# A change to a kernel

A Trainium2 kernel in raw Bass. Each change is traced through the code before it is run; then its result is given, and at the end why.

## The inputs

From the reference program:

~~~python
kernel_name = 'mk_conv_preact_d1_conv_nhwc768_04c878'
_drawn_inputs = setup_inputs
def setup_inputs(seed: int = 0):
    np.random.seed(seed)
    _w = jnp.asarray
    def _rec_inputs():
        import jax
        import jax.numpy as jnp
        _gk = jax.random.key(seed)
        x = -0.0001538 + 1 * jax.random.normal(jax.random.fold_in(_gk, 1), (8, 32, 32, 768), jnp.float32)
        return x
    x = _rec_inputs()
    def _L0_conv_setup():
        import jax, jax.numpy as jnp
        import numpy as np
        NUM_HEADS = 12
        DIM = 768
        HEAD_DIM = DIM // NUM_HEADS
        SCALE = HEAD_DIM ** (-0.5)
        def _rot_half(t):
            d = t.shape[-1] // 2
            return jnp.concatenate([-t[..., d:], t[..., :d]], axis=-1)
        def _apply_rope_cat(t, rope):
            sin, cos = jnp.split(rope, 2, axis=-1)
            return t * cos + _rot_half(t) * sin
        key = jax.random.key(seed)
        ks = jax.random.split(key, 6)
        B, H, W = (8, 32, 32)
        x = jax.random.normal(ks[0], (B, H, W, DIM), dtype=jnp.float32)
        rope = jax.random.normal(ks[1], (H * W, 2 * HEAD_DIM), dtype=jnp.float32)
        qkv_w = jax.random.normal(ks[2], (DIM, 3 * DIM), dtype=jnp.float32) * DIM ** (-0.5)
        qkv_b = jax.random.normal(ks[3], (3 * DIM,), dtype=jnp.float32) * 0.02
        proj_w = jax.random.normal(ks[4], (DIM, DIM), dtype=jnp.float32) * DIM ** (-0.5)
        proj_b = jax.random.normal(ks[5], (DIM,), dtype=jnp.float32) * 0.02
        return {'x': x, 'rope': rope, 'qkv_w': qkv_w, 'qkv_b': qkv_b, 'proj_w': proj_w, 'proj_b': proj_b}
    _L0_conv_all = _L0_conv_setup()
    _L0_conv_in = {k: v for k, v in _L0_conv_all.items() if k in ('rope', 'qkv_w', 'qkv_b', 'proj_w', 'proj_b', )}
    del _L0_conv_all
    return {
        "x": x,
        "L0_conv_rope": _L0_conv_in["rope"],
        "L0_conv_qkv_w": _L0_conv_in["qkv_w"],
        "L0_conv_qkv_b": _L0_conv_in["qkv_b"],
        "L0_conv_proj_w": _L0_conv_in["proj_w"],
        "L0_conv_proj_b": _L0_conv_in["proj_b"],
    }
def setup_inputs(seed=0):
    import zlib
    import numpy as np
    out = dict(_drawn_inputs(seed))
    spreads = {}
    factors = {'L0_conv_proj_b': 2.98}
    for name, (base, spread) in spreads.items():
        noise = np.random.default_rng([zlib.crc32(name.encode()), seed]).standard_normal(out[name].shape)
        drawn = base * np.exp(spread * noise) if base else spread * noise
        out[name] = jnp.asarray(drawn.astype(out[name].dtype))
    for name, factor in factors.items():
        out[name] = (out[name] * factor).astype(out[name].dtype)
    return out
~~~

## The kernel

This version passes the check below. Parts that the changes do not touch are left out, as marked.

~~~python
from contextlib import ExitStack
import concourse.bass as bass
from concourse import mybir
B, N, C, H = 8, 1024, 768, 12
D = C // H
P = 128
CT = C // P
PAIRS = H // 2
GROUP = C // 32
GROUP_P = GROUP // CT
Q = 512
KT = N // P
STEPS = 2 * 2 * (KT // 2)
UNITS = 4
EPS = 1e-5
SCALE = float(D) ** -0.5
WSLOTS = PAIRS + 2
PROD = 3 * CT
MID, LAST, FINAL = "mid", "last", "final"
X_JOBS = [("tr", 1), ("q", 0), ("q", 1), ("k", 0), ("k", 1), ("v", 0), ("v", 1), ("tr", 0)]
X_FIRST = 7
V_PLAN = {8: [("v", 0, 5)], 9: [("v", 0, 5)], 10: [("v", 0, 5)], 11: [("v", 0, 3), ("v", 1, 2)],
          12: [("v", 1, 5)], 13: [("v", 1, 5)], 14: [("v", 1, 6)]}
X_PLAN = {
    MID: {0: [("q", 0, 9)], 1: [("q", 0, 9)], 2: [("q", 1, 9)], 3: [("q", 1, 9)],
          4: [("k", 0, 9)], 5: [("k", 0, 9)], 6: [("k", 1, 9)], 7: [("k", 1, 9)],
          **V_PLAN},
    LAST: {4: [("q", 0, 18)], 5: [("q", 1, 18)], 6: [("k", 0, 18)], 7: [("k", 1, 18)],
           **V_PLAN},
    FINAL: {},
}
EVAC = {
    MID: {1: ("q", 0), 3: ("q", 1), 5: ("k", 0), 7: ("k", 1), 11: ("v", 0), 14: ("v", 1)},
    LAST: {4: ("q", 0), 5: ("q", 1), 6: ("k", 0), 7: ("k", 1), 11: ("v", 0), 14: ("v", 1)},
    FINAL: {},
}
def mx(head, half, lo, hi, nxt=False):
    return [("max", head, half, i, nxt) for i in range(lo, hi)]
Y_PLAN = {
    0: (mx(0, 1, 0, 2), mx(0, 1, 2, 4)), 1: (mx(0, 1, 4, 6), mx(0, 1, 6, 8)),
    2: ([("row", 0, 1, False)], [("sum", -1)]),
    3: (mx(1, 0, 0, 2), mx(1, 0, 2, 3)), 4: (mx(1, 0, 3, 5), mx(1, 0, 5, 6)),
    5: (mx(1, 0, 6, 7), mx(1, 0, 7, 8)), 6: ([("row", 1, 0, False)], [("sum", 0)]),
    7: (mx(1, 1, 0, 1), mx(1, 1, 1, 3)), 8: (mx(1, 1, 3, 4), mx(1, 1, 4, 5)),
    9: (mx(1, 1, 5, 6), mx(1, 1, 6, 8)), 10: ([("row", 1, 1, False)], [("sum", 1)]),
    12: ([("sum", 2)], []),
    13: (mx(0, 0, 0, 2, True), mx(0, 0, 2, 4, True)),
    14: (mx(0, 0, 4, 6, True), mx(0, 0, 6, 8, True)),
    15: ([("row", 0, 0, True)], []),
}
Y_FIRST = 9
def y_plan(kind):
    keep = lambda jobs: [j for j in jobs if kind != FINAL or j[-1] is not True]
    return {s: (keep(a), keep(b)) for s, (a, b) in Y_PLAN.items()}
def y_index(kind):
    order = [j for s in sorted(Y_PLAN) for part in y_plan(kind)[s] for j in part]
    return {j: n for n, j in enumerate(order)}
Y_JOBS = len(y_index(MID))
Y_LAST = len(y_index(FINAL))
ROW_0 = y_index(MID)[("row", 0, 0, True)]
POOL_SETUP, DVE_SETUP = 6, 8
def ahead(eng, *values):
    for value in values:
        if not isinstance(value, int):
            eng.to_reg(value)
    return values
def each_iteration(eng, body):
    with eng.Fori(0, B - 1) as b:
        with eng.Fori(0, PAIRS - 1) as p:
            body(b * PAIRS + p, b, p, MID)
        body(b * PAIRS + (PAIRS - 1), b, PAIRS - 1, LAST)
    with eng.Fori(0, PAIRS - 1) as p:
        body(p + (B - 1) * PAIRS, B - 1, p, MID)
    body(B * PAIRS - 1, B - 1, PAIRS - 1, FINAL)
def phase1(nc, xT, wqkv, bqkv, ropeT, od, rd):
    fp32, f32r = mybir.dt.float32, mybir.dt.float32r
    ALU, ACT, AX = mybir.AluOpType, mybir.ActivationFunctionType, mybir.AxisListType
    x_v = xT.rearrange("b (p t) n -> b t p n", t=CT)
    w_v = wqkv.rearrange("s o (p t) n -> s o p (t n)", t=CT)
    with ExitStack() as ctx:
        def sb(name, shape, dt=fp32):
            return ctx.enter_context(nc.sbuf_tensor(name, shape, dt))
        def ps(name, shape):
            return ctx.enter_context(nc.psum_tensor(name, shape, fp32))
        def sem(name):
            return ctx.enter_context(nc.semaphore(name))
# ... lines 87 to 93 left out
        rot = sb("rot", [P, N])
        hi = {"q": sb("q_hi", [P, N], f32r), "k": sb("k_hi", [P, N], f32r)}
        lo = {"q": sb("q_lo", [P, N], f32r), "k": sb("k_lo", [P, N], f32r)}
        qa = [sb(f"qa{h}", [P, N], f32r) for h in range(2)]
        qb = [sb(f"qb{h}", [P, N], f32r) for h in range(2)]
# ... lines 99 to 157 left out
        gn_dve, gn_pe, gn_pool = sem("gn_dve"), sem("gn_pe"), sem("gn_pool")
        def x_count(it, job):
            return it * len(X_JOBS) + X_FIRST + X_JOBS.index(job) + 1
        def y_count(it, n):
            return it * Y_JOBS + Y_FIRST + n + 1
        def w_job(it, o):
            return it * 3 + {"k": 4, "v": 5, "q": 6}[o]
        def x_taken(it, job):
            return x_count(it, job) + 1
        def y_taken(it, n):
            return y_count(it, n) + 1
        W_BUF = {"q": 0, "k": 1, "v": 0}
        block = ctx.enter_context(nc.Block())
        @block.sync
        def _(sp):
            def load_w(job, slot, o):
                job, slot = ahead(sp, job, slot)
                if not (isinstance(job, int) and job == 0):
                    sp.wait_ge(wlo_done, job)
                sp.dma_start(w_raw[:], w_v[bass.ds(slot, 1), "qkv".index(o)]).then_inc(w_load, 16)
            def load_norm_tile(b, t):
                b, split = ahead(sp, b, b * CT + (t - 1))
                if t >= 2:
                    sp.wait_ge(xlo_done, split)
                sp.dma_start(xs[:, t % 2, :], x_v[bass.ds(b, 1), t]).then_inc(xn_load[t % 2], 16)
# ... lines 183 to 189 left out
            def spread(split, h):
                sp.wait_ge(qklo_done, split)
                part = slice(h * D, h * D + D)
                for dst, src in ((qa[h][0:D, :], hi["q"]), (qa[h][D:P, :], lo["q"]), (qb[h][0:D, :], hi["q"]),
                                 (ka[h][0:D, :], hi["k"]), (ka[h][D:P, :], hi["k"]), (kb[h][0:D, :], lo["k"])):
                    sp.dma_start(dst.bitcast(fp32), src[part, :].bitcast(fp32)).then_inc(set_load[h], 16)
            def sums_to_columns(it, h, taken):
                lo_rows, taken = ahead(sp, it * 4 + (3 if h == 0 else 1), taken)
                sp.wait_ge(lorow_done, lo_rows)
                sp.wait_ge(y_free, taken)
                sp.dma_start(cols[:, 0, :], rows[0:1, :]).then_inc(cols_load, 16)
                sp.dma_start(cols[:, 1, :], rows[D:D + 1, :]).then_inc(cols_load, 16)
# ... lines 202 to 211 left out
            def store_output(it, h):
                slot, outputs = ahead(sp, it + 1 if h == 0 else it, it * 2 + (3 if h == 0 else 2))
                sp.wait_ge(out_done, outputs)
                sp.dma_start(od[bass.ds(slot, 1), h * D:h * D + D, :],
                             recip_b[h * D:h * D + D, :]).then_inc(od_store, 16)
# ... lines 217 to 236 left out
            def body(it, b, p, kind):
                e = it + 1
                nxt = kind != FINAL
                Y = y_index(kind)
                norm = kind == LAST
                old, split = ahead(sp, it * STEPS + 1, it * 2 + 2)
                sp.wait_ge(st_done, old)
                spread(split, 1)
                if nxt:
                    if not (isinstance(b, int) and b == B - 1):
                        used, normed, nb = ahead(sp, it + CT, b * CT + CT, b + 1)
                        sp.wait_ge(xst_done, used)
                        sp.wait_ge(xlo_done, normed)
                        sp.dma_start(xs[:, 0, :], x_v[bass.ds(nb, 1), bass.ds(p, 1)]).then_inc(xst_load, 16)
                    if norm:
                        used, _ = ahead(sp, it + (CT + 1), w_job(it, "k"))
                        sp.wait_ge(xst_done, used)
                    load_w(w_job(it, "k"), (p + 1) % PAIRS if norm else p + 1, "k")
                if norm:
                    for t in range(CT):
                        load_norm_tile(b + 1, t)
                sums_to_columns(it, 1, y_taken(it, Y[("sum", -1)]))
                if nxt:
                    load_w(w_job(it, "v"), (p + 1) % PAIRS if norm else p + 1, "v")
                if kind == MID:
                    rotate(e, "q")
                spread_reciprocals(it, 1)
                store_output(it, 1)
                if kind == LAST:
                    rotate(e, "q")
                if nxt:
                    load_w(w_job(it, "q"), p + 2, "q")
                    rotate(e, "k")
                sums_to_columns(it, 0, y_taken(it, Y[("sum", 1)]))
                if nxt:
                    old, split = ahead(sp, it * STEPS + (STEPS // 2 + 1), e * 2 + 2)
                    sp.wait_ge(st_done, old)
                    spread(split, 0)
                spread_reciprocals(it, 0)
                store_output(it, 0)
# ... lines 277 to 283 left out
        def _(pool):
# ... lines 285 to 299 left out
            g.affine_select(out=gv, in_=gv, compare_op=ALU.is_ge, fill=0.0, base=GROUP_P - 1,
                            pattern=[[GROUP_P, P // GROUP_P], [0, GROUP_P]],
                            channel_multiplier=-1).then_inc(pool_setup, 1)
            def split_w(job, o, free):
                pool.wait_ge(whi_done, job + 1)
                if free is not None:
                    pool.wait_ge(x_done, free)
                g.tensor_tensor(w_lo[:, W_BUF[o], :], w_raw[:], w_hi[:, W_BUF[o], :],
                                ALU.subtract).then_inc(wlo_done, 1)
            def rope(e, o):
                pool.wait_ge(rot_load[o], e * 64 + 64)
                g.tensor_tensor(raw[o][:], raw[o][:], cos2[:], ALU.mult).then_inc(mul1_done, 1)
                g.tensor_tensor(rot[:], rot[:], sin2[:], ALU.mult).then_inc(mul_done, 1)
            def add_up(it, s, Y):
                u, r = divmod(s, 4)
                if r == 0:
                    return
                pool.wait_ge(hi_done, it * STEPS + s + 1)
                if r == 1:
                    pool.wait_ge(fold_done, it * 4 + u + 1)
                    g.tensor_tensor(acc[:], p_hi[:, 0], p_hi[:, 1], ALU.add).then_inc(acc_done, 1)
                else:
                    pool.wait_ge(acc_done, it * 12 + 3 * u + r + 2)
                    g.tensor_tensor(acc[:], acc[:], p_hi[:, r], ALU.add).then_inc(acc_done, 1)
                if r == 3:
                    pool.wait_ge(acc_done, it * 12 + 3 * u + 6)
                    pool.wait_ge(y_done, y_count(it, Y[("sum", u - 1)]))
                    g.tensor_tensor(acc_sum[:], acc[:, 0], acc[:, 1], ALU.add).then_inc(fold_done, 1)
            def normalise(it, h, folds=None):
                if h == 1:
                    pool.wait_ge(fold_done, folds)
                pool.wait_ge(rb_load, it * 32 + (32 if h == 0 else 16))
                pool.wait_ge(u_free, it * 4 + (3 if h == 0 else 1))
                part = slice(h * D, h * D + D)
                g.tensor_tensor(recip_b[part, :], numer[part, :], recip_b[part, :],
                                ALU.mult).then_inc(out_done, 1)
                if h == 1:
                    pool.wait_ge(out_done, it * 2 + 2)
            def group_rstd(b):
                pool.wait_ge(gn_dve, b * 5 + 5)
                g.tensor_tensor(rstd[:], gvar[:], minus_half[:], ALU.pow).then_inc(gn_pool, 1)
            group_rstd(0)
            split_w(0, "q", None)
            split_w(1, "k", None)
            split_w(2, "v", 2)
            rope(0, "q")
            rope(0, "k")
            split_w(3, "q", 6)
            def body(it, b, p, kind):
                Y = y_index(kind)
                nxt = kind != FINAL
                for s in range(STEPS):
                    if s == 0 and kind == LAST:
                        group_rstd(b + 1)
                    if s + 1 < STEPS:
                        add_up(it, s + 1, Y)
                    if nxt and s == 2:
                        split_w(w_job(it, "k"), "k", it * 8 + 4)
                    if nxt and s == (5 if kind == MID else 7):
                        rope(it + 1, "q")
                    if s == 6:
                        normalise(it, 1, it * 4 + 3)
                        if nxt:
                            split_w(w_job(it, "v"), "v", x_count(it, ("q", 1)))
                    if nxt and s == 9:
                        rope(it + 1, "k")
                    if s == 14:
                        normalise(it, 0)
                    if nxt and s == 15:
                        split_w(w_job(it, "q"), "q", x_count(it, ("v", 1)))
            each_iteration(pool, body)
            normalise(B * PAIRS, 1, B * PAIRS * 4 + 1)
        @block.scalar
        def _(act):
            a = nc.scalar
            def split_w(job, o, free):
                act.wait_ge(w_load, job * 16 + 16)
                if free is not None:
                    act.wait_ge(x_done, free)
                a.copy(w_hi[:, W_BUF[o], :], w_raw[:]).then_inc(whi_done, 1)
            def exps(it, s):
                u, r = divmod(s, 4)
                act.wait_ge(st_done, it * STEPS + s + 2)
                act.wait_ge(pv_done, it * STEPS + s + 1)
                act.wait_ge(acc_done, it * 12 + 3 * u + max(r, 1))
                a.activation(p_hi[:, r], st[:, s % 2], ACT.Exp, scale=SCALE).then_inc(hi_done, 1)
                a.activation(st[:, s % 2], st[:, s % 2], ACT.Exp, scale=SCALE).then_inc(exp_done, 1)
            def evacuate(e, count, o, half):
                act.wait_ge(bias_done, e + 1)
                if o != "v" and half == 0 and not (isinstance(e, int) and e == 0):
                    act.wait_ge(qklo_done, e * 2 + ("qk".index(o) - 1))
                act.wait_ge(x_done, count)
                n = "qkv".index(o)
                a.activation(raw[o][:, half * Q:half * Q + Q], bx[:], ACT.Identity,
                             bias=bias_now[:, n:n + 1]).then_inc(x_free, 1)
            def round_qk(e, o):
                n = "qk".index(o)
                act.wait_ge(add_done, e * 2 + n + 1)
                if not (isinstance(e, int) and e == 0):
                    act.wait_ge(set_load[1], e * 96)
                a.copy(hi[o][:], raw[o][:]).then_inc(qkhi_done, 1)
            def v_hi(e, h, count, free):
                act.wait_ge(x_done, count)
                if free is not None:
                    act.wait_ge(pv_done, free)
                a.copy(vs[h][:, :, D:2 * D], bx[:].rearrange("p (t d) -> p t d", d=D)).then_inc(vhi_done, 1)
            def minus_max_row(e, h, half, count):
                act.wait_ge(y_done, count)
                a.copy(qb[h][D:D + 1, half * Q:half * Q + Q], by[D:D + 1, :]).then_inc(y_free, 1)
            def hi_sum_row(it, u, count):
                act.wait_ge(y_done, count)
                if u == 0:
                    act.wait_ge(cols_load, it * 64 + 32)
                elif u == 2:
                    act.wait_ge(cols_load, it * 64 + 64)
                half = u % 2
                a.copy(rows[0:1, half * Q:half * Q + Q], by[0:1, :]).then_inc(y_free, 1)
            def unit_out(it, u):
                act.wait_ge(pv_done, it * STEPS + 4 * u + 8)
                act.wait_ge(u_free, it * 4 + u + 1)
                a.copy(t1[:], u1[D:P, :]).then_inc(t1_done, 1)
                if u == 0:
                    act.wait_ge(cols_load, it * 64 + 32)
                elif u == 2:
                    act.wait_ge(cols_load, it * 64 + 64)
                half = u % 2
                a.copy(rows[D:D + 1, half * Q:half * Q + Q], u2[D:D + 1, :]).then_inc(lorow_done, 1)
            def round_x(b, t):
                act.wait_ge(xnorm_done, b * CT + t + 1)
                a.copy(xn_hi[:, t, :], xs[:, t % 2, :]).then_inc(xhi_done, 1)
            act.wait_ge(consts_dma, 80)
            act.wait_ge(dve_setup, DVE_SETUP)
            act.wait_ge(pool_setup, POOL_SETUP)
            split_w(0, "q", None)
            for t in range(CT):
                round_x(0, t)
            split_w(1, "k", None)
            evacuate(0, 1, "q", 0)
            evacuate(0, 2, "q", 1)
            split_w(2, "v", 2)
            evacuate(0, 3, "k", 0)
            evacuate(0, 4, "k", 1)
            round_qk(0, "q")
            evacuate(0, 5, "v", 0)
            evacuate(0, 6, "v", 1)
            round_qk(0, "k")
            v_hi(0, 0, 7, None)
            split_w(3, "q", 6)
            minus_max_row(0, 0, 0, Y_FIRST)
            exps(0, 0)
            def body(it, b, p, kind):
                Y = y_index(kind)
                nxt = kind != FINAL
                e = it + 1
                for s in range(STEPS):
                    if s == 0:
                        v_hi(it, 1, x_count(it, ("tr", 1)), it * STEPS + 4)
                    if s < STEPS - 1:
                        exps(it, s + 1)
                    if kind == LAST and 1 <= s <= 3:
                        round_x(b + 1, 2 * (s - 1))
                        round_x(b + 1, 2 * (s - 1) + 1)
                    if s == 2:
                        minus_max_row(it, 0, 1, y_count(it, Y[("row", 0, 1, False)]))
                        hi_sum_row(it, -1, y_count(it, Y[("sum", -1)]))
                    if s == 6:
                        minus_max_row(it, 1, 0, y_count(it, Y[("row", 1, 0, False)]))
                        hi_sum_row(it, 0, y_count(it, Y[("sum", 0)]))
                    if s == 10:
                        minus_max_row(it, 1, 1, y_count(it, Y[("row", 1, 1, False)]))
                        hi_sum_row(it, 1, y_count(it, Y[("sum", 1)]))
                    if s == 12:
                        hi_sum_row(it, 2, y_count(it, Y[("sum", 2)]))
                    if nxt and s == 15:
                        minus_max_row(e, 0, 0, y_count(it, Y[("row", 0, 0, True)]))
                    if s % 4 == 3:
                        unit_out(it, s // 4)
                    if s in EVAC[kind]:
                        o, half = EVAC[kind][s]
                        evacuate(e, x_count(it, (o, half)), o, half)
                    if nxt and s == 2:
                        split_w(w_job(it, "k"), "k", it * 8 + 4)
                    if nxt and s == 6:
                        split_w(w_job(it, "v"), "v", x_count(it, ("q", 1)))
                    if nxt and s == (6 if kind == MID else 8):
                        round_qk(e, "q")
                    if nxt and s == 10:
                        round_qk(e, "k")
                    if nxt and s == 15:
                        exps(it, STEPS)
                        v_hi(e, 0, x_count(it, ("tr", 0)), it * STEPS + 12)
                        split_w(w_job(it, "q"), "q", x_count(it, ("v", 1)))
            each_iteration(act, body)
            hi_sum_row(B * PAIRS, -1, y_count(B * PAIRS - 1, Y_LAST))
        @block.vector
        def _(dve):
            v = nc.vector
            def tile_stats(n, k):
                dve.wait_ge(xst_load, n * 16 + 16)
                v.bn_stats(stats[:, bass.ds(k * 2, 1), :], xs[:, 0, 0:Q])
                v.bn_stats(stats[:, bass.ds(k * 2 + 1, 1), :], xs[:, 0, Q:N]).then_inc(xst_done, 1)
            def group_stats(b, n):
                dve.wait_ge(xst_done, n)
                v.memset(gdev[:], 0.0)
                v.bn_aggr(mv[:], stats[:].rearrange("p k s -> p (k s)")).then_inc(gn_dve, 1)
                dve.wait_ge(gn_pe, b * 2 + 1)
                v.tensor_copy(gmean[:], bx[:, 0:1]).then_inc(gn_dve, 1)
                dve.wait_ge(gn_dve, b * 5 + 2)
                v.tensor_tensor(gdev[:, 0:1], mv[:, 0:1], gmean[:], ALU.subtract).then_inc(gn_dve, 1)
                dve.wait_ge(gn_dve, b * 5 + 3)
                v.scalar_tensor_tensor(gdev[:, 1:2], gdev[:, 0:1], gdev[:, 0:1], mv[:, 1:2],
                                       ALU.mult, ALU.add).then_inc(gn_dve, 1)
                dve.wait_ge(gn_pe, b * 2 + 2)
                v.tensor_scalar(gvar[:], bx[:, 2:3], EPS, None, ALU.add).then_inc(gn_dve, 1)
                dve.wait_ge(gn_pool, b + 1)
            def norm_tile(b, t):
                dve.wait_ge(xn_load[t % 2], b * 48 + 16 * (t // 2) + 16)
                v.tensor_scalar(xs[:, t % 2, :], xs[:, t % 2, :], gmean[:], rstd[:],
                                ALU.subtract, ALU.mult).then_inc(xnorm_done, 1)
            def x_lo(b, t):
                dve.wait_ge(xhi_done, b * CT + t + 1)
                v.tensor_tensor(xn_lo[:, t, :], xs[:, t % 2, :], xn_hi[:, t, :],
                                ALU.subtract).then_inc(xlo_done, 1)
            def pair_bias(pair):
                v.tensor_copy(bias_now[:], bias[:, bass.ds(pair, 1), :]).then_inc(bias_done, 1)
            def p_low(it, s):
                dve.wait_ge(exp_done, it * STEPS + s + 1)
                dve.wait_ge(pv_done, it * STEPS + s + 3)
                v.tensor_tensor(p_lo[:, s % 2], st[:, s % 2], p_hi[:, s % 4],
                                ALU.subtract).then_inc(lo_done, 1)
            def rope_add(e, o):
                n = "qk".index(o)
                dve.wait_ge(mul1_done, e * 2 + n + 1)
                dve.wait_ge(mul_done, e * 2 + n + 1)
                v.tensor_tensor(raw[o][:], raw[o][:], rot[:], ALU.add).then_inc(add_done, 1)
            def qk_lo(e, o):
                n = "qk".index(o)
                dve.wait_ge(qkhi_done, e * 2 + n + 1)
                v.tensor_tensor(lo[o][:], raw[o][:], hi[o][:], ALU.subtract).then_inc(qklo_done, 1)
            def v_lo(e, h):
                dve.wait_ge(vhi_done, e * 2 + h + 1)
                v.tensor_tensor(vs[h][:, :, 0:D], bx[:].rearrange("p (t d) -> p t d", d=D),
                                vs[h][:, :, D:2 * D], ALU.subtract).then_inc(x_free, 1)
            def maximum(count, i):
                dve.wait_ge(y_done, count)
                v.tensor_reduce(maxes[:, i // 2, i % 2:i % 2 + 1], by[:], AX.X, ALU.max,
                                negate=True).then_inc(y_free, 1)
                if i == 7:
                    dve.wait_ge(y_free, count + 1)
                    v.tensor_tensor(neg_m[:], maxes[:, :, 0], maxes[:, :, 1], ALU.min).then_inc(negm_done, 1)
            def unit_sum(it, u):
                h, half = divmod(u, 2)
                dve.wait_ge(t1_done, it * 4 + u + 1)
                v.tensor_tensor(t1[:], u1[0:D, :], t1[:], ALU.add).then_inc(t2_done, 1)
                dve.wait_ge(t2_done, it * 4 + u + 1)
                if u == 0:
                    dve.wait_ge(out_done, it * 2 + 1)
                elif u == 2:
                    dve.wait_ge(out_done, it * 2 + 2)
                v.tensor_tensor(numer[h * D:h * D + D, half * Q:half * Q + Q], u2[0:D, :], t1[:],
                                ALU.add).then_inc(u_free, 1)
            def reciprocals(it, h):
                n = it * 2 + (2 if h == 0 else 1)
                dve.wait_ge(cols_load, it * 64 + (64 if h == 0 else 32))
                v.tensor_tensor(cols[:, 0, :], cols[:, 0, :], cols[:, 1, :], ALU.add).then_inc(colsum_done, 1)
                dve.wait_ge(colsum_done, n)
                v.reciprocal(cols_inv[:], cols[:, 0, :]).then_inc(recip_done, 1)
# ... lines 567 to 584 left out
            for t in range(CT):
                tile_stats(t, t)
            group_stats(0, CT)
            for t in range(CT):
                norm_tile(0, t)
                if t >= 1:
                    x_lo(0, t - 1)
            x_lo(0, CT - 1)
            rope_add(0, "q")
            qk_lo(0, "q")
            rope_add(0, "k")
            qk_lo(0, "k")
            v_lo(0, 0)
            for i in range(8):
                maximum(i + 1, i)
            p_low(0, 0)
            def body(it, b, p, kind):
                Y, plan = y_index(kind), y_plan(kind)
                nxt = kind != FINAL
                e = it + 1
                def maxima(jobs):
                    for j in jobs:
                        if j[0] == "max":
                            maximum(y_count(it, Y[j]), j[3])
                for s in range(STEPS):
                    before, after = plan.get(s, ([], []))
                    if s == 0:
                        v_lo(it, 1)
                        if nxt:
                            pair_bias(p + 1 if kind == MID else 0)
                        if kind == LAST:
                            tile_stats(it + CT, CT - 1)
                    maxima(before)
                    if s < STEPS - 1 or nxt:
                        p_low(it, s + 1)
                    maxima(after)
                    if kind == LAST and s == 0:
                        group_stats(b + 1, it + (CT + 1))
                    if kind == LAST and 1 <= s <= 3:
                        for t in (2 * s - 2, 2 * s - 1):
                            norm_tile(b + 1, t)
                        for t in (2 * s - 2, 2 * s - 1):
                            x_lo(b + 1, t)
                    if s == 4:
                        reciprocals(it, 1)
                    if nxt and s == (6 if kind == MID else 8):
                        rope_add(e, "q")
                        qk_lo(e, "q")
                    if kind == MID and s == 8 and not (isinstance(b, int) and b == B - 1):
                        tile_stats(it + CT, p)
                    if nxt and s == 10:
                        rope_add(e, "k")
                        qk_lo(e, "k")
                    if s == 12:
                        reciprocals(it, 0)
                    if s % 4 == 3:
                        unit_sum(it, s // 4)
                    if nxt and s == 15:
                        v_lo(e, 0)
            each_iteration(dve, body)
            reciprocals(B * PAIRS, 1)
        @block.tensor
        def _(pe):
            t_ = nc.tensor
            def project(e, o, half, first, last, xc, w):
                for i in range(first, last):
                    t, kind = divmod(i, 3)
                    if i == 0:
                        pe.wait_ge(x_free, xc)
                        pe.wait_ge(wlo_done, w + 1)
                    wt, xt = ((w_hi, xn_hi), (w_hi, xn_lo), (w_lo, xn_hi))[kind]
                    m = t_.matmul(bx[:], wt[:, W_BUF[o], t * P:t * P + P], xt[:, t, half * Q:half * Q + Q],
                                  start=i == 0, stop=i == PROD - 1)
                    if i == PROD - 1:
                        m.then_inc(x_done, 1)
            def transpose_v(h, xc):
                pe.wait_ge(x_free, xc)
                part = slice(h * D, h * D + D)
                t_.matmul(bx[:, 0:D], raw["v"][part, 0:P], ident[part, part], start=True, stop=True)
                for t in range(1, KT):
                    m = t_.transpose(bx[:, t * D:t * D + D], raw["v"][part, t * P:t * P + P], ident[part, part])
                m.then_inc(x_done, 1)
            def group_mean(b, xc):
                if xc is not None:
                    pe.wait_ge(x_free, xc)
                pe.wait_ge(gn_dve, b * 5 + 1)
                t_.matmul(bx[:, 0:1], group[:], mv[:, 0:1], start=True, stop=True).then_inc(gn_pe, 1)
                pe.wait_ge(gn_dve, b * 5 + 4)
                t_.matmul(bx[:, 2:3], group[:], gdev[:, 1:2], start=True, stop=True).then_inc(gn_pe, 1)
            def scores(it, s):
                h, half, kp = s // 8 % 2, s // 4 % 2, s % 4
                if s % 4 == 0:
                    pe.wait_ge(set_load[h], (it + s // STEPS) * 96 + 96)
                    if s % STEPS == 0:
                        pe.wait_ge(y_free, y_taken(it + s // STEPS - 1, ROW_0))
                    else:
                        pe.wait_ge(y_free, y_taken(it, y_index(MID)[("row", h, half, False)]))
                pe.wait_ge(lo_done, it * STEPS + s + 1)
                for j in range(2):
                    key = slice((2 * kp + j) * P, (2 * kp + j) * P + P)
                    qs = slice(half * Q, half * Q + Q)
                    t_.matmul(st[:, s % 2, j, :], ka[h][:, key], qa[h][:, qs], start=True, stop=False)
                    m = t_.matmul(st[:, s % 2, j, :], kb[h][0:D + 1, key], qb[h][0:D + 1, qs],
                                  start=False, stop=True)
                m.then_inc(st_done, 1)
            def values(it, s):
                u, kp = divmod(s, 4)
                h = u // 2
                if kp == 0:
                    if u == 0:
                        pe.wait_ge(x_free, x_taken(it - 1, ("tr", 0)))
                    elif u == 2:
                        pe.wait_ge(x_free, x_taken(it, ("tr", 1)))
                    pe.wait_ge(u_free, it * 4 + u + 1)
                    pe.wait_ge(lorow_done, it * 4 + u + 1)
                pe.wait_ge(hi_done, it * STEPS + s + 1)
                for j in range(2):
                    t_.matmul(u1[:], vs[h][:, 2 * kp + j, 0:2 * D], p_hi[:, s % 4, j, :],
                              start=kp == 0 and j == 0, stop=kp == 3 and j == 1)
                pe.wait_ge(lo_done, it * STEPS + s + 3)
                for j in range(2):
                    m = t_.matmul(u2[:], vs[h][:, 2 * kp + j, D:3 * D], p_lo[:, s % 2, j, :],
                                  start=kp == 0 and j == 0, stop=kp == 3 and j == 1)
                m.then_inc(pv_done, 1)
            def y_job(it, e, j, count):
                pe.wait_ge(y_free, count)
                if j[0] == "max":
                    _, h, half, i, _ = j
                    if i == 0 and half == 0:
                        pe.wait_ge(set_load[h], e * 96 + 96)
                    qt, kh = half * 4 + i // 2, i % 2
                    m = t_.matmul(by[:], qa[h][:, qt * P:qt * P + P], ka[h][:, kh * Q:kh * Q + Q],
                                  start=True, stop=True)
                elif j[0] == "row":
                    _, h, half, _ = j
                    pe.wait_ge(negm_done, e * 4 + 2 * h + half + 1)
                    for i in range(4):
                        m = t_.matmul(by[:, i * P:i * P + P], neg_m[:, i:i + 1].to_broadcast([P, P]),
                                      ident_r[:], start=True, stop=True)
                else:
                    pe.wait_ge(fold_done, it * 4 + j[1] + 2)
                    m = t_.matmul(by[:], ones[:], acc_sum[:], start=True, stop=True)
                m.then_inc(y_done, 1)
            pe.wait_ge(dve_setup, DVE_SETUP)
            pe.wait_ge(pool_setup, POOL_SETUP)
            group_mean(0, None)
            pe.wait_ge(xlo_done, CT)
            for n, (o, half) in enumerate([("q", 0), ("q", 1), ("k", 0), ("k", 1), ("v", 0), ("v", 1)]):
                project(0, o, half, 0, PROD, n + 1, n // 2)
            transpose_v(0, X_FIRST)
            for i in range(8):
                y_job(0, 0, ("max", 0, 0, i, False), i + 1)
            y_job(0, 0, ("row", 0, 0, False), Y_FIRST)
            scores(0, 0)
            def body(it, b, p, kind):
                Y, plan = y_index(kind), y_plan(kind)
                e = it + 1
                done = {}
                def projections(s, part, parts):
                    todo = [(o, half) for o, half, n in X_PLAN[kind].get(s, []) for _ in range(n)]
                    for o, half in todo[len(todo) * part // parts:len(todo) * (part + 1) // parts]:
                        i = done.get((o, half), 0)
                        if kind == LAST and (o, half, i) == ("q", 0, 0):
                            pe.wait_ge(xlo_done, b * CT + 2 * CT)
                        w = it * 3 + {"q": 3, "k": 4, "v": 5}[o]
                        project(e, o, half, i, i + 1, x_count(it, (o, half)), w)
                        done[(o, half)] = i + 1
                def y_jobs(jobs):
                    for j in jobs:
                        y_job(it, e if j[-1] is True else it, j, y_count(it, Y[j]))
                for s in range(STEPS):
                    before, after = plan.get(s, ([], []))
                    if s == 0:
                        transpose_v(1, x_count(it, ("tr", 1)))
                    if s < STEPS - 1:
                        scores(it, s + 1)
                    y_jobs(before[:1])
                    projections(s, 0, 2)
                    y_jobs(before[1:])
                    values(it, s)
                    y_jobs(after[:1])
                    projections(s, 1, 2)
                    y_jobs(after[1:])
                    if kind == LAST and s == 0:
                        group_mean(b + 1, x_count(it, ("q", 0)))
                    if kind != FINAL and s == STEPS - 1:
                        scores(it, STEPS)
                        transpose_v(0, x_count(it, ("tr", 0)))
            each_iteration(pe, body)
            last = B * PAIRS - 1
            y_job(last, last, ("sum", 3), y_count(last, Y_LAST))
def phase2(nc, xT, wp, bp, od, out):
    fp32, f32r = mybir.dt.float32, mybir.dt.float32r
    ALU = mybir.AluOpType
    wp_v = wp.rearrange("(t p) n -> p t n", p=P)
    x_v = xT.rearrange("b (t p) n -> b p t n", p=P)
    out_v = out.rearrange("b (t p) n -> b p t n", p=P)
    od_v = od.rearrange("s p n -> p s n")
    with ExitStack() as ctx:
        def sb(name, shape, dt=fp32):
            return ctx.enter_context(nc.sbuf_tensor(name, shape, dt))
        def sem(name):
            return ctx.enter_context(nc.semaphore(name))
# ... lines 788 to 794 left out
        banks = [ctx.enter_context(nc.psum_tensor(f"proj{c}", [P, Q], fp32)) for c in range(CT)]
# ... lines 796 to 803 left out
        def _(sp):
            sp.dma_start(w_raw[:], wp_v).then_inc(w_load, 16)
            sp.dma_start(bias[:], bp).then_inc(w_load, 16)
            def load(b, h, first):
                cols = slice(h * Q, h * Q + Q)
                b, slot, split, stored = ahead(sp, b, b * PAIRS + 1, b * 2 + (h - 1), b * 16)
                if not first:
                    sp.wait_ge(lo_done, split)
                sp.dma_start(att[h][:], od_v[:, bass.ds(slot, PAIRS), cols]).then_inc(att_load[h], 16)
                if not first:
                    sp.wait_ge(out_store[h], stored)
                sp.dma_start(res[h][:], x_v[bass.ds(b, 1), :, :, cols]).then_inc(res_load[h], 16)
            def store(b, h):
                b, done = ahead(sp, b, b * 12 + (6 * h + 6))
                sp.wait_ge(out_done, done)
                sp.dma_start(out_v[bass.ds(b, 1), :, :, h * Q:h * Q + Q], res[h][:]).then_inc(out_store[h], 16)
            load(0, 0, True)
            load(0, 1, True)
            with sp.Fori(0, B - 1) as b:
# ... lines 823 to 833 left out
            def split(b, h, first):
                act.wait_ge(att_load[h], b * 16 + 16)
                if not first:
                    act.wait_ge(proj_done, b * 12 + (6 * h - 6))
                nc.scalar.copy(att_hi[h][:], att[h][:]).then_inc(hi_done, 1)
# ... lines 839 to 847 left out
            def split(b, h, first):
                dve.wait_ge(hi_done, b * 2 + h + 1)
                if not first:
                    dve.wait_ge(proj_done, b * 12 + (6 * h - 6))
                nc.vector.tensor_tensor(att_lo[h][:], att[h][:], att_hi[h][:], ALU.subtract).then_inc(lo_done, 1)
            def finish(b, h):
                dve.wait_ge(res_load[h], b * 16 + 16)
                for c in range(CT):
                    dve.wait_ge(proj_done, b * 12 + (6 * h + c + 1))
                    nc.vector.scalar_tensor_tensor(res[h][:, c, :], banks[c][:], bias[:, c:c + 1], res[h][:, c, :],
                                                   ALU.add, ALU.add).then_inc(out_done, 1)
# ... lines 859 to 885 left out
def build(nc, xT, wqkv, bqkv, ropeT, wp, bp, out):
    fp32 = mybir.dt.float32
    od = nc.dram_tensor("attention_out", [B * PAIRS + 1, P, N], fp32, kind="Internal").ap()
    rd = nc.dram_tensor("reciprocals", [N], fp32, kind="Internal").ap()
    phase1(nc, xT, wqkv, bqkv, ropeT, od, rd)
    phase2(nc, xT, wp, bp, od, out)
def kernel(x, L0_conv_rope, L0_conv_qkv_w, L0_conv_qkv_b, L0_conv_proj_w, L0_conv_proj_b):
# ... lines 893 to 906 left out
    args = [nc.dram_tensor(n, v.shape, mybir.dt.from_np(v.dtype), kind="ExternalInput").ap()
            for n, v in arrays.items()]
    out = nc.dram_tensor("yT", [B, C, N], mybir.dt.float32, kind="ExternalOutput").ap()
# ... lines 910 to 914 left out
~~~

## The check

Each version is built for the chip and then run in the instruction-level simulator with its race detector on. The run must end, and the outputs must be finite and agree with the reference within bounds. A version can fail by a data race, a semaphore race, a deadlock, NaN or inf, wrong values, a read of memory that it has not written, or a refusal by the build. The simulator fills memory that was never written with NaN and refuses most reads of bytes that still belong to an earlier tile.

## Change 1, to the kernel above

~~~diff
--- before.py
+++ after.py
@@ -19,41 +19,49 @@
 MID, LAST, FINAL = "mid", "last", "final"
 X_JOBS = [("tr", 1), ("q", 0), ("q", 1), ("k", 0), ("k", 1), ("v", 0), ("v", 1), ("tr", 0)]
 X_FIRST = 7
-V_PLAN = {8: [("v", 0, 5)], 9: [("v", 0, 5)], 10: [("v", 0, 5)], 11: [("v", 0, 3), ("v", 1, 2)],
-          12: [("v", 1, 5)], 13: [("v", 1, 5)], 14: [("v", 1, 6)]}
+V_PLAN = {8: ([("v", 0, 2)], [("v", 0, 3)]), 9: ([("v", 0, 4)], [("v", 0, 4)]), 10: ([("v", 0, 5)], []),
+          11: ([("v", 1, 5)], [("v", 1, 5)]), 12: ([("v", 1, 2)], [("v", 1, 2)]),
+          13: ([("v", 1, 2)], [("v", 1, 2)])}
 X_PLAN = {
-    MID: {0: [("q", 0, 9)], 1: [("q", 0, 9)], 2: [("q", 1, 9)], 3: [("q", 1, 9)],
-          4: [("k", 0, 9)], 5: [("k", 0, 9)], 6: [("k", 1, 9)], 7: [("k", 1, 9)],
+    MID: {0: ([], [("q", 0, 8)]), 1: ([("q", 0, 5)], [("q", 0, 5)]),
+          2: ([("q", 1, 5)], [("q", 1, 5)]), 3: ([("q", 1, 4)], [("q", 1, 4)]),
+          4: ([("k", 0, 5)], [("k", 0, 5)]), 5: ([("k", 0, 4)], [("k", 0, 4)]),
+          6: ([("k", 1, 6)], [("k", 1, 6)]), 7: ([("k", 1, 6)], []),
           **V_PLAN},
-    LAST: {4: [("q", 0, 18)], 5: [("q", 1, 18)], 6: [("k", 0, 18)], 7: [("k", 1, 18)],
+    LAST: {4: ([("q", 0, 9)], [("q", 0, 9)]), 5: ([("q", 1, 9)], [("q", 1, 9)]),
+           6: ([("k", 0, 9)], [("k", 0, 9)]), 7: ([("k", 1, 9)], [("k", 1, 9)]),
            **V_PLAN},
     FINAL: {},
 }
 EVAC = {
-    MID: {1: ("q", 0), 3: ("q", 1), 5: ("k", 0), 7: ("k", 1), 11: ("v", 0), 14: ("v", 1)},
-    LAST: {4: ("q", 0), 5: ("q", 1), 6: ("k", 0), 7: ("k", 1), 11: ("v", 0), 14: ("v", 1)},
+    MID: {1: ("q", 0), 3: ("q", 1), 5: ("k", 0), 7: ("k", 1), 10: ("v", 0), 13: ("v", 1)},
+    LAST: {4: ("q", 0), 5: ("q", 1), 6: ("k", 0), 7: ("k", 1), 10: ("v", 0), 13: ("v", 1)},
     FINAL: {},
 }
-def mx(head, half, lo, hi, nxt=False):
-    return [("max", head, half, i, nxt) for i in range(lo, hi)]
+def mx(head, half, i, nxt=False):
+    return [("max", head, half, i, nxt)]
 Y_PLAN = {
-    0: (mx(0, 1, 0, 2), mx(0, 1, 2, 4)), 1: (mx(0, 1, 4, 6), mx(0, 1, 6, 8)),
-    2: ([("row", 0, 1, False)], [("sum", -1)]),
-    3: (mx(1, 0, 0, 2), mx(1, 0, 2, 3)), 4: (mx(1, 0, 3, 5), mx(1, 0, 5, 6)),
-    5: (mx(1, 0, 6, 7), mx(1, 0, 7, 8)), 6: ([("row", 1, 0, False)], [("sum", 0)]),
-    7: (mx(1, 1, 0, 1), mx(1, 1, 1, 3)), 8: (mx(1, 1, 3, 4), mx(1, 1, 4, 5)),
-    9: (mx(1, 1, 5, 6), mx(1, 1, 6, 8)), 10: ([("row", 1, 1, False)], [("sum", 1)]),
-    12: ([("sum", 2)], []),
-    13: (mx(0, 0, 0, 2, True), mx(0, 0, 2, 4, True)),
-    14: (mx(0, 0, 4, 6, True), mx(0, 0, 6, 8, True)),
-    15: ([("row", 0, 0, True)], []),
+    0: (mx(0, 1, 3), mx(0, 1, 4), mx(0, 1, 5), []),
+    1: (mx(0, 1, 6), mx(0, 1, 7), [("row", 0, 1, False)], []),
+    2: ([], [("sum", -1)], mx(1, 0, 0), []),
+    3: (mx(1, 0, 1), mx(1, 0, 2), mx(1, 0, 3), []),
+    4: (mx(1, 0, 4), mx(1, 0, 5), mx(1, 0, 6), []),
+    5: (mx(1, 0, 7), [("row", 1, 0, False)], [], [("sum", 0)]),
+    6: (mx(1, 1, 0), mx(1, 1, 1), mx(1, 1, 2), []),
+    7: (mx(1, 1, 3), mx(1, 1, 4), mx(1, 1, 5), []),
+    8: (mx(1, 1, 6), mx(1, 1, 7), [("row", 1, 1, False)], []),
+    9: ([], [], [("sum", 1)], []),
+    12: (mx(0, 0, 0, True), mx(0, 0, 1, True), mx(0, 0, 2, True), [("sum", 2)]),
+    13: (mx(0, 0, 3, True), mx(0, 0, 4, True), mx(0, 0, 5, True), mx(0, 0, 6, True)),
+    14: (mx(0, 0, 7, True), [("row", 0, 0, True)], [], []),
+    15: (mx(0, 1, 0, True), mx(0, 1, 1, True), mx(0, 1, 2, True), []),
 }
-Y_FIRST = 9
+Y_FIRST = 12
 def y_plan(kind):
     keep = lambda jobs: [j for j in jobs if kind != FINAL or j[-1] is not True]
-    return {s: (keep(a), keep(b)) for s, (a, b) in Y_PLAN.items()}
+    return [tuple(keep(jobs) for jobs in Y_PLAN.get(s, ([], [], [], []))) for s in range(STEPS)]
 def y_index(kind):
-    order = [j for s in sorted(Y_PLAN) for part in y_plan(kind)[s] for j in part]
+    order = [j for places in y_plan(kind) for jobs in places for j in jobs]
     return {j: n for n, j in enumerate(order)}
 Y_JOBS = len(y_index(MID))
 Y_LAST = len(y_index(FINAL))
@@ -359,13 +367,13 @@
                         rope(it + 1, "q")
                     if s == 6:
                         normalise(it, 1, it * 4 + 3)
-                        if nxt:
-                            split_w(w_job(it, "v"), "v", x_count(it, ("q", 1)))
-                    if nxt and s == 9:
+                    if nxt and s == (4 if kind == MID else 6):
+                        split_w(w_job(it, "v"), "v", x_count(it, ("q", 1)))
+                    if nxt and s == 8:
                         rope(it + 1, "k")
                     if s == 14:
                         normalise(it, 0)
-                    if nxt and s == 15:
+                    if nxt and s == 14:
                         split_w(w_job(it, "q"), "q", x_count(it, ("v", 1)))
             each_iteration(pool, body)
             normalise(B * PAIRS, 1, B * PAIRS * 4 + 1)
@@ -445,33 +453,25 @@
             round_qk(0, "k")
             v_hi(0, 0, 7, None)
             split_w(3, "q", 6)
-            minus_max_row(0, 0, 0, Y_FIRST)
+            minus_max_row(0, 0, 0, Y_FIRST - 3)
             exps(0, 0)
             def body(it, b, p, kind):
-                Y = y_index(kind)
+                Y, plan = y_index(kind), y_plan(kind)
                 nxt = kind != FINAL
                 e = it + 1
                 for s in range(STEPS):
                     if s == 0:
                         v_hi(it, 1, x_count(it, ("tr", 1)), it * STEPS + 4)
-                    if s < STEPS - 1:
+                    if s < STEPS - 1 or nxt:
                         exps(it, s + 1)
+                    for j in [j for place in plan[s] for j in place]:
+                        if j[0] == "row":
+                            minus_max_row(e if j[-1] else it, j[1], j[2], y_count(it, Y[j]))
+                        elif j[0] == "sum":
+                            hi_sum_row(it, j[1], y_count(it, Y[j]))
                     if kind == LAST and 1 <= s <= 3:
                         round_x(b + 1, 2 * (s - 1))
                         round_x(b + 1, 2 * (s - 1) + 1)
-                    if s == 2:
-                        minus_max_row(it, 0, 1, y_count(it, Y[("row", 0, 1, False)]))
-                        hi_sum_row(it, -1, y_count(it, Y[("sum", -1)]))
-                    if s == 6:
-                        minus_max_row(it, 1, 0, y_count(it, Y[("row", 1, 0, False)]))
-                        hi_sum_row(it, 0, y_count(it, Y[("sum", 0)]))
-                    if s == 10:
-                        minus_max_row(it, 1, 1, y_count(it, Y[("row", 1, 1, False)]))
-                        hi_sum_row(it, 1, y_count(it, Y[("sum", 1)]))
-                    if s == 12:
-                        hi_sum_row(it, 2, y_count(it, Y[("sum", 2)]))
-                    if nxt and s == 15:
-                        minus_max_row(e, 0, 0, y_count(it, Y[("row", 0, 0, True)]))
                     if s % 4 == 3:
                         unit_out(it, s // 4)
                     if s in EVAC[kind]:
@@ -479,14 +479,13 @@
                         evacuate(e, x_count(it, (o, half)), o, half)
                     if nxt and s == 2:
                         split_w(w_job(it, "k"), "k", it * 8 + 4)
-                    if nxt and s == 6:
+                    if nxt and s == (4 if kind == MID else 6):
                         split_w(w_job(it, "v"), "v", x_count(it, ("q", 1)))
-                    if nxt and s == (6 if kind == MID else 8):
+                    if nxt and s == (7 if kind == MID else 8):
                         round_qk(e, "q")
                     if nxt and s == 10:
                         round_qk(e, "k")
-                    if nxt and s == 15:
-                        exps(it, STEPS)
+                    if nxt and s == 14:
                         v_hi(e, 0, x_count(it, ("tr", 0)), it * STEPS + 12)
                         split_w(w_job(it, "q"), "q", x_count(it, ("v", 1)))
             each_iteration(act, body)
@@ -598,6 +597,8 @@
             for i in range(8):
                 maximum(i + 1, i)
             p_low(0, 0)
+            for i in range(3):
+                maximum(Y_FIRST - 2 + i, i)
             def body(it, b, p, kind):
                 Y, plan = y_index(kind), y_plan(kind)
                 nxt = kind != FINAL
@@ -607,17 +608,16 @@
                         if j[0] == "max":
                             maximum(y_count(it, Y[j]), j[3])
                 for s in range(STEPS):
-                    before, after = plan.get(s, ([], []))
                     if s == 0:
                         v_lo(it, 1)
                         if nxt:
                             pair_bias(p + 1 if kind == MID else 0)
                         if kind == LAST:
                             tile_stats(it + CT, CT - 1)
-                    maxima(before)
+                    maxima(plan[s][0] + plan[s][1])
                     if s < STEPS - 1 or nxt:
                         p_low(it, s + 1)
-                    maxima(after)
+                    maxima(plan[s][2] + plan[s][3])
                     if kind == LAST and s == 0:
                         group_stats(b + 1, it + (CT + 1))
                     if kind == LAST and 1 <= s <= 3:
@@ -627,19 +627,19 @@
                             x_lo(b + 1, t)
                     if s == 4:
                         reciprocals(it, 1)
-                    if nxt and s == (6 if kind == MID else 8):
+                    if nxt and s == (7 if kind == MID else 8):
                         rope_add(e, "q")
                         qk_lo(e, "q")
-                    if kind == MID and s == 8 and not (isinstance(b, int) and b == B - 1):
-                        tile_stats(it + CT, p)
                     if nxt and s == 10:
                         rope_add(e, "k")
                         qk_lo(e, "k")
+                    if kind == MID and s == 11 and not (isinstance(b, int) and b == B - 1):
+                        tile_stats(it + CT, p)
                     if s == 12:
                         reciprocals(it, 0)
                     if s % 4 == 3:
                         unit_sum(it, s // 4)
-                    if nxt and s == 15:
+                    if nxt and s == 14:
                         v_lo(e, 0)
             each_iteration(dve, body)
             reciprocals(B * PAIRS, 1)
@@ -734,42 +734,41 @@
             transpose_v(0, X_FIRST)
             for i in range(8):
                 y_job(0, 0, ("max", 0, 0, i, False), i + 1)
-            y_job(0, 0, ("row", 0, 0, False), Y_FIRST)
+            y_job(0, 0, ("row", 0, 0, False), Y_FIRST - 3)
             scores(0, 0)
+            for i in range(3):
+                y_job(0, 0, ("max", 0, 1, i, False), Y_FIRST - 2 + i)
             def body(it, b, p, kind):
                 Y, plan = y_index(kind), y_plan(kind)
                 e = it + 1
                 done = {}
-                def projections(s, part, parts):
-                    todo = [(o, half) for o, half, n in X_PLAN[kind].get(s, []) for _ in range(n)]
-                    for o, half in todo[len(todo) * part // parts:len(todo) * (part + 1) // parts]:
+                def projections(s, part):
+                    for o, half, n in X_PLAN[kind].get(s, ([], []))[part]:
                         i = done.get((o, half), 0)
                         if kind == LAST and (o, half, i) == ("q", 0, 0):
                             pe.wait_ge(xlo_done, b * CT + 2 * CT)
                         w = it * 3 + {"q": 3, "k": 4, "v": 5}[o]
-                        project(e, o, half, i, i + 1, x_count(it, (o, half)), w)
-                        done[(o, half)] = i + 1
+                        project(e, o, half, i, i + n, x_count(it, (o, half)), w)
+                        done[(o, half)] = i + n
                 def y_jobs(jobs):
                     for j in jobs:
                         y_job(it, e if j[-1] is True else it, j, y_count(it, Y[j]))
                 for s in range(STEPS):
-                    before, after = plan.get(s, ([], []))
                     if s == 0:
                         transpose_v(1, x_count(it, ("tr", 1)))
-                    if s < STEPS - 1:
+                    if s < STEPS - 1 or kind != FINAL:
                         scores(it, s + 1)
-                    y_jobs(before[:1])
-                    projections(s, 0, 2)
-                    y_jobs(before[1:])
+                    y_jobs(plan[s][0])
+                    projections(s, 0)
+                    if kind != FINAL and s == 14:
+                        transpose_v(0, x_count(it, ("tr", 0)))
+                    y_jobs(plan[s][1])
                     values(it, s)
-                    y_jobs(after[:1])
-                    projections(s, 1, 2)
-                    y_jobs(after[1:])
+                    y_jobs(plan[s][2])
+                    projections(s, 1)
+                    y_jobs(plan[s][3])
                     if kind == LAST and s == 0:
                         group_mean(b + 1, x_count(it, ("q", 0)))
-                    if kind != FINAL and s == STEPS - 1:
-                        scores(it, STEPS)
-                        transpose_v(0, x_count(it, ("tr", 0)))
             each_iteration(pe, body)
             last = B * PAIRS - 1
             y_job(last, last, ("sum", 3), y_count(last, Y_LAST))
~~~

### Trace

1. Hunks in order.
- V_PLAN, X_PLAN and EVAC become (before, after) pairs; they touch bank `bx`, `x_done` and `x_free`.
- Y_PLAN gets four places per step, three maxima of (0,1) move to step 15 of the previous trip, and Y_FIRST becomes 12: bank `by`, `y_done`, `y_free`, `maxes`, `neg_m`.
- Pool: `split_w` v, rope k and `split_w` q move.
- ACT: row and sum copies follow the plan; `exps(it, STEPS)`, `v_hi`, both `split_w` and `round_qk` q move.
- DVE: three more prologue maxima; rope_add q, `tile_stats` and `v_lo` move.
- PE: three more prologue jobs; `scores(it, 16)` goes to the top of step 15, `transpose_v(0)` to step 14; `project` takes ranges.

2. Does every projection still have 18 products? MID: q0 8+5+5, q1 5+5+4+4, k0 5+5+4+4, k1 6+6+6. v0 is 2+3+4+4+5 and v1 is 5+5+2+2+2+2. LAST gives 9+9 for q and k. All are 18, so `i == PROD - 1` fires once each. Order stays q0..v1, with completion at steps 1, 3, 5, 7, 10, 13 in MID and 4 to 7, 10, 13 in LAST. EVAC matches each. No accumulation shares `bx` with another job, since the next `i == 0` waits `x_free`.

3. Are the y counts consistent? Jobs per trip: 32 maxima, 4 rows, 4 sums, so Y_JOBS is 40. The prologue has 8 maxima, a row and 3 maxima: 12. The row waits `y_free` 9 and is awaited as `y_done` 9 (`Y_FIRST - 3`). The extra maxima wait `y_free` 10, 11, 12, and DVE waits `y_done` 10, 11, 12. The first body job waits 13, which is the starting 1 plus 12. `scores(0, 0)` waits `y_taken(-1, ROW_0)`: three jobs follow that row, so ROW_0 = 36, giving -40+12+36+1+1 = 10, the value after the prologue row. Exact.

4. Does FINAL break the indices? Dropping the `True` jobs only shifts places from step 12. Sum 2 moves earlier, but ACT, Pool and PE all take `y_index(kind)`. `scores` uses `y_index(MID)` for rows at steps 1, 5 and 8, before any drop. Y_LAST is 28 and sum 3 takes that index. Consistent.

5. Do the early maxima (0,1,0..2,True) read the right `qa[0]`/`ka[0]`? They have `half == 1`, so no `set_load` wait of their own. On the same queue (0,0,0,True) waited `set_load[0]` for e at step 12. Conversely `spread(split, 0)` overwrites these after `st_done` at it*16+9, i.e. `scores(it, 7)`; the old (0,1,7) ran at step 1, earlier on PE, whose matmuls the Trainium skill's PSUM page says complete in program order. Closed on both sides.

6. Can `maxes` or `neg_m` be overwritten while in use? The first maximum of (0,1) waits `y_done` of a job behind row (0,0), and that row waits `negm_done`. So the `ALU.min` has finished reading `maxes`, and the row has read `neg_m`. The fold itself waits `y_free` count+1 for the same-engine read.

7. Can PE hang at step 12 on `set_load[0]`? The spread needs `qklo_done` for k from DVE step 10, `lorow_done` from ACT step 7 and sum 1 freed at ACT step 9. DVE step 10 needs `exps(it, 11)`, hence `scores(it, 11)` and `values(it, 7)`, and Pool's rope k at step 8. All stand before PE step 12. ACT step 11 `unit_out` waits columns that the same SP sequence issues before the spread. No cycle in the printed part; `rotate` and `spread_reciprocals` are left out.

8. Does `split_w` v at step 4 wait backwards? ACT needs `w_load`; SP issues it after sum -1 is freed (ACT step 2) and `wlo_done` of k (Pool step 2). Its buffer 0 is free at `x_done` of q1, PE step 3, or step 5 in LAST where the split is at 6. Pool waits `whi_done`. Rope q follows at Pool step 5 or 7. Later things never gate it.

9. MID step 7 puts `round_qk` q behind evacuation of k1. DVE first does maxima 3 and 4, `p_low(8)` and max 5, then rope_add q, then `unit_sum`. PE's max 5 comes after `values(it, 7)`, which needs `p_low(7)` from DVE step 6. Rope q was at Pool step 5. `values(it, 8)` waits `u_free` from that `unit_sum`, yet nothing before `unit_sum` needs PE step 8. It proceeds. In LAST step 8, maxima 6 and 7 precede `p_low(9)`; PE issues both before `values(it, 8)`, which needs only `p_low(8)`.

10. Sums: `add_up` with r=3 at Pool steps 2, 6, 10, 14 waits sums -1, 0, 1, 2 at PE steps 2, 5, 9, 12. Each sum waits a fold from Pool steps 14 (previous trip), 2, 6, 10. The row buffer is guarded: u=0 at ACT step 5 waits `cols_load` it*64+32, and u=2 waits +64. Nothing is circular.

11. Step 14: PE issues max 7, `transpose_v(0)`, the row, `values`. The transpose waits `x_free` past v1's evacuation (ACT step 13), so `raw["v"]` is complete. `v_hi` waits `x_done` and `pv_done` it*16+12; with the offset 4 implied by `exps`, that is `values(it, 7)`, the last use of `vs[0]`. `v_lo` waits `vhi_done`, and `values(it+1, 0)` waits `x_free`. `split_w` q waits `x_done` of v1, finished at step 13.

12. Step 15: `scores(it, 16)` waits `p_low(14)`, so its `st` slot is consumed, and row (0,0), freed by ACT step 14. `exps(it, 16)` waits `pv_done` it*16+17, `values(it, 12)`, and `acc_done` it*12+13, Pool's `add_up(13)`, covering both readers of `p_hi[:, 0]`. DVE takes maxima 0 and 1 before `p_low(16)`; PE issues both before `values(it, 15)`, which needs only `p_low(15)`. Max 2 follows on both engines.

13. `tile_stats` at step 11: the next load of `xs[:, 0]` waits `xst_done` it+CT, so the delay only postpones SP. `pair_bias` at step 0 comes after `v_lo`, which depends through tr1 and `v_hi` on the step-13 evacuation. LAST step 0: `group_stats` waits PE's `group_mean`, after max 5 on both; `bx` has no open group as LAST starts projecting at step 4. Step 1 takes the row copy before `round_x`; that row needs only DVE's maxima 6 and 7, ahead of `norm_tile`.

14. New operands are none; every tile keeps its shape and engine. Left-out SP prologue and ending lines may use Y_FIRST or Y_LAST symbolically; the printed lines show no conflict.

15. Weighing: no fault was found. The riskiest new access is the step-15 maxima of the next pair, reading `qa[0]` and reusing `maxes`; `pe.wait_ge(set_load[h], e * 96 + 96)` at step 12 and the row's `negm_done` wait close it. The remaining risk is a cycle through the unseen `rotate`. A pass is forecast.

Verdict before the run: it passes the check (chance of passing: 86 in 100).

### Result

The version passed the check.

## Why change 1 passed

A near version deadlocked:

~~~text
DeadlockException: Deadlock detected!
simulate(): machine quiescent with 7 timeline(s) still parked — deadlock:
  Core 0: DVE waits for PE, PE waits for ACT, ACT waits for DVE.
  The program has branches, so an instruction said to be still to come may never run.
  Core 0: DVE is stuck at I-3046 (TensorReduce, kernel.py:544): y_done (Sem110) is 219 and must be >= 220. PE I-3982 (Matmult, kernel.py:716) adds 1 on each pass of its loop, and PE is stuck in that loop at I-6983; 148 more instructions would add to it.
[cut]
~~~

From that version to this one:

~~~diff
--- before.py
+++ after.py
@@ -465,7 +465,4 @@
                     if s < STEPS - 1 or nxt:
                         exps(it, s + 1)
-                    if kind == LAST and 1 <= s <= 3:
-                        round_x(b + 1, 2 * (s - 1))
-                        round_x(b + 1, 2 * (s - 1) + 1)
                     for j in [j for place in plan[s] for j in place]:
                         if j[0] == "row":
@@ -473,4 +470,7 @@
                         elif j[0] == "sum":
                             hi_sum_row(it, j[1], y_count(it, Y[j]))
+                    if kind == LAST and 1 <= s <= 3:
+                        round_x(b + 1, 2 * (s - 1))
+                        round_x(b + 1, 2 * (s - 1) + 1)
                     if s % 4 == 3:
                         unit_out(it, s // 4)
~~~

The place where it could most easily have broken is a LAST trip at step 2. There the new plan puts `("sum", -1)` directly before `mx(1, 0, 0)` on bank `by`. PE may issue that maximum only when ACT has copied the sum, by `pe.wait_ge(y_free, count)`. DVE takes the maximum before it runs `norm_tile(b + 1, t)` for tiles 2 and 3, and ACT's `round_x` waits for those tiles through `xnorm_done`. So ACT must call `hi_sum_row` before `round_x`. The passing version's order does this: its row-and-sum loop stands ahead of `if kind == LAST and 1 <= s <= 3:`.

The near version had the two the other way round. DVE stops wanting `y_done` 220, and 5 * 40 + 12 + 7 + 1 = 220. That is trip 5, the first LAST trip, job 7, `("max", 1, 0, 0, False)`; 219 is the sum before it. PE's stopping place is given only as I-6983, and ACT's is not in the printed part: likely PE at that job's `y_free` wait and ACT at `round_x(b + 1, 2)`. That gives exactly the cycle DVE, PE, ACT, DVE in the message. The rule comes from the code and the message.

The old kernel had `round_x` first too, but its step 2 held no maximum after the sum, so the cycle was absent.

On a chip. No chip run of this version is shown, and a pass in the simulator leaves that open.

The trace in hindsight. Step 13 came nearest: it tested `round_x` against a row copy, but only at step 1. The edge that deadlocks in the near version is step 2's `("sum", -1)` before `mx(1, 0, 0)`, and no step followed it; step 15 named the step-15 maxima as riskiest instead.

Four false statements, in steps 1, 9 and 12. Step 1, `EVAC` becomes "(before, after) pairs": it keeps one `(o, half)` per step, and only the steps of v0 and v1 change, from 11 and 14 to 10 and 13. Step 9, `values(it, 8)` "needs only `p_low(8)`": it also waits `x_free`, `u_free`, `lorow_done` and `hi_done`. Step 12, `values(it, 15)` "needs only `p_low(15)`": it also waits `hi_done`. Step 12 also speaks of "both readers of `p_hi[:, 0]`": there are three, since `p_low(it, 12)` reads `p_hi[:, s % 4]` too; it is covered because `values(it, 12)` waits for it through `lo_done`. None of these changes the outcome.

Step 7 left `rotate` and `spread_reciprocals` unseen, and step 14 the left-out prologue and ending; the run's end settles for the simulator that they add no deadlock.

To carry over. When jobs sharing one PSUM bank are re-planned across engines, check at each step whether the engine that frees the bank first waits for something another engine does only after the next job on that bank; test every step of such a block, since here step 1 was harmless and step 2 was not.
